# Linear-attention + FFN kernel: queries and keys computed a trip earlier, x and h low-part work moved between the vector and GpSimd engines

A Trainium2 kernel in raw Bass, reviewed for correctness before it was run.

## The reference

~~~python
import numpy as np
import jax
import jax.numpy as jnp
def _softmax(x, axis=-1):
    return jax.nn.softmax(x, axis=axis)
def _gelu(x):
    return jax.nn.gelu(x, approximate=True)
def _silu(x):
    return jax.nn.silu(x)
def _sigmoid(x):
    return jax.nn.sigmoid(x)
def _layernorm(x, axis=-1, eps=1e-05):
    m = jnp.mean(x, axis=axis, keepdims=True)
    v = jnp.var(x, axis=axis, keepdims=True)
    return (x - m) / jnp.sqrt(v + eps)
def _scatter_add(tgt, idx, src, axis=0):
    return tgt.at[idx].add(src)
def _segment_sum(src, seg, n):
    return jax.ops.segment_sum(src, seg, n)
kernel_name = 'mk_prb_d1_jaxref_r8_17422f'
def setup_inputs(seed: int=0):
    np.random.seed(seed)
    _w = jnp.asarray
    def _L0_attn_setup():
        import jax, jax.numpy as jnp
        import numpy as np
        DECAY = 0.99
        T_BLK = 128
        def _decay_mats(N_blk, dtype):
            i = jnp.arange(T_BLK, dtype=jnp.float32)[:, None]
            j = jnp.arange(T_BLK, dtype=jnp.float32)[None, :]
            decays = jnp.tril(jnp.asarray(DECAY, jnp.float32) ** (i - j)).astype(dtype)
            bi = jnp.arange(N_blk, dtype=jnp.float32)[:, None]
            bj = jnp.arange(N_blk, dtype=jnp.float32)[None, :]
            block_decay = DECAY ** T_BLK
            block_decays = jnp.tril(DECAY * jnp.asarray(block_decay, jnp.float32) ** (bi - bj)).astype(dtype)
            return (decays, block_decays)
        key = jax.random.key(seed)
        ks = jax.random.split(key, 8)
        B, T, E = (4, 512, 128)
        Dk, Dv = (128, 128)
        s = 0.02
        return {'x': jax.random.normal(ks[0], (B, T, E), jnp.float32), 'Wv': jax.random.normal(ks[1], (E, Dv), jnp.float32) * s, 'Wk': jax.random.normal(ks[2], (E, Dk), jnp.float32) * s, 'bk': jax.random.normal(ks[3], (Dk,), jnp.float32) * s, 'Wq': jax.random.normal(ks[4], (E, Dk), jnp.float32) * s, 'bq': jax.random.normal(ks[5], (Dk,), jnp.float32) * s, 'Wo': jax.random.normal(ks[6], (Dv, E), jnp.float32) * s}
    _L0_attn_in = _L0_attn_setup()
    def _L0_ffn_setup():
        import jax, jax.numpy as jnp
        import numpy as np
        DIM = 128
        HIDDEN = 384
        SCALE = 1.0 / 127.0
        def _dequant(w_int, dtype):
            return w_int.astype(dtype) * jnp.asarray(SCALE, dtype)
        key = jax.random.key(seed)
        k_x, k_g, k_u, k_d = jax.random.split(key, 4)
        x = jax.random.normal(k_x, (4, 256, DIM), dtype=jnp.float32)
        w_gate = jax.random.randint(k_g, (HIDDEN, DIM), -127, 128, dtype=jnp.int32)
        w_up = jax.random.randint(k_u, (HIDDEN, DIM), -127, 128, dtype=jnp.int32)
        w_down = jax.random.randint(k_d, (DIM, HIDDEN), -127, 128, dtype=jnp.int32)
        return {'x': x, 'w_gate': w_gate, 'w_up': w_up, 'w_down': w_down}
    _L0_ffn_in = _L0_ffn_setup()
    _d = {'L0_attn_x': _L0_attn_in['x'], 'L0_attn_Wv': _L0_attn_in['Wv'], 'L0_attn_Wk': _L0_attn_in['Wk'], 'L0_attn_bk': _L0_attn_in['bk'], 'L0_attn_Wq': _L0_attn_in['Wq'], 'L0_attn_bq': _L0_attn_in['bq'], 'L0_attn_Wo': _L0_attn_in['Wo'], 'L0_ffn_w_gate': _L0_ffn_in['w_gate'], 'L0_ffn_w_up': _L0_ffn_in['w_up'], 'L0_ffn_w_down': _L0_ffn_in['w_down']}
    _x0 = _d['L0_attn_x']
    _d['L0_attn_x'] = jax.random.normal(jax.random.fold_in(jax.random.key(seed), 1), (8, 512, 128), dtype=_x0.dtype)
    del _x0
    return _d
def reference(L0_attn_x, L0_attn_Wv, L0_attn_Wk, L0_attn_bk, L0_attn_Wq, L0_attn_bq, L0_attn_Wo, L0_ffn_w_gate, L0_ffn_w_up, L0_ffn_w_down):
    def _L0_attn_ref(x, Wv, Wk, bk, Wq, bq, Wo):
        import jax, jax.numpy as jnp
        import numpy as np
        DECAY = 0.99
        T_BLK = 128
        def _decay_mats(N_blk, dtype):
            i = jnp.arange(T_BLK, dtype=jnp.float32)[:, None]
            j = jnp.arange(T_BLK, dtype=jnp.float32)[None, :]
            decays = jnp.tril(jnp.asarray(DECAY, jnp.float32) ** (i - j)).astype(dtype)
            bi = jnp.arange(N_blk, dtype=jnp.float32)[:, None]
            bj = jnp.arange(N_blk, dtype=jnp.float32)[None, :]
            block_decay = DECAY ** T_BLK
            block_decays = jnp.tril(DECAY * jnp.asarray(block_decay, jnp.float32) ** (bi - bj)).astype(dtype)
            return (decays, block_decays)
        B, T, E = x.shape
        N_blk = T // T_BLK
        decays, block_decays = _decay_mats(N_blk, x.dtype)
        v = x @ Wv * (1.0 - DECAY)
        k = jax.nn.sigmoid(x @ Wk + bk)
        q = jax.nn.sigmoid(x @ Wq + bq)
        Dv, Dk = (v.shape[-1], k.shape[-1])
        v = v.reshape(B, N_blk, T_BLK, Dv)
        k = k.reshape(B, N_blk, T_BLK, Dk)
        q = q.reshape(B, N_blk, T_BLK, Dk)
        a = jnp.einsum('bntd,bnsd->bnts', q, k) * decays
        y = jnp.einsum('bnts,bnsv->bntv', a, v)
        kv_blk = jnp.einsum('bntd,bntv->bndv', k, v * decays[T_BLK - 1, :, None])
        kv2 = jnp.concatenate([jnp.zeros_like(kv_blk[:, :1]), kv_blk[:, :-1]], axis=1)
        kv = jnp.einsum('nm,bmdv->bndv', block_decays, kv2)
        y2 = jnp.einsum('bntd,bndv->bntv', q, kv) * decays[:, :1]
        y = (y + y2).reshape(B, T, Dv)
        return y @ Wo
    def _L0_ffn_ref(x, w_gate, w_up, w_down):
        import jax, jax.numpy as jnp
        import numpy as np
        DIM = 128
        HIDDEN = 384
        SCALE = 1.0 / 127.0
        def _dequant(w_int, dtype):
            return w_int.astype(dtype) * jnp.asarray(SCALE, dtype)
        wg = _dequant(w_gate, x.dtype)
        wu = _dequant(w_up, x.dtype)
        wd = _dequant(w_down, x.dtype)
        gate = jnp.einsum('bsd,hd->bsh', x, wg)
        up = jnp.einsum('bsd,hd->bsh', x, wu)
        h = jax.nn.silu(gate) * up
        return jnp.einsum('bsh,dh->bsd', h, wd)
    x = L0_attn_x
    xn = _layernorm(x, axis=-1)
    x = x + _L0_attn_ref(xn, L0_attn_Wv, L0_attn_Wk, L0_attn_bk, L0_attn_Wq, L0_attn_bq, L0_attn_Wo) + _L0_ffn_ref(xn, L0_ffn_w_gate, L0_ffn_w_up, L0_ffn_w_down)
    return x
_drawn_inputs = setup_inputs
def setup_inputs(seed=0):
    import zlib
    import numpy as np
    out = dict(_drawn_inputs(seed))
    spreads = {}
    factors = {'L0_attn_Wv': 22.209,
     'L0_attn_Wk': 64.0,
     'L0_attn_bk': 64.0,
     'L0_attn_Wq': 64.0,
     'L0_attn_bq': 64.0,
     'L0_attn_Wo': 22.449}
    for name, (base, spread) in spreads.items():
        noise = np.random.default_rng([zlib.crc32(name.encode()), seed]).standard_normal(out[name].shape)
        drawn = base * np.exp(spread * noise) if base else spread * noise
        out[name] = jnp.asarray(drawn.astype(out[name].dtype))
    for name, factor in factors.items():
        out[name] = (out[name] * factor).astype(out[name].dtype)
    return out
~~~

## The kernel before

This version passed the check below.

~~~python
from contextlib import ExitStack
import numpy as np
import concourse.bass as bass
from concourse import mybir
F32 = mybir.dt.float32
F32R = mybir.dt.float32r
I32 = mybir.dt.int32
ALU = mybir.AluOpType
ACT = mybir.ActivationFunctionType
P = 128
EPS = 1e-5
DECAY = 0.99
SCALE = 1.0 / 127.0
def build(nc, x, attn_w, ffn_w, decay, out):
    B, T, E = x.shape
    HID = ffn_w.shape[2]
    NB = T // P
    NH = HID // P
    LB = NB - 1
    assert E == P and T == 512 and HID % P == 0
    with ExitStack() as ctx:
        def sb(name, shape, dt=F32):
            return ctx.enter_context(nc.sbuf_tensor(name, shape, dt))
        def psum(name):
            return ctx.enter_context(nc.psum_tensor(name, [P, T], F32))
        def sem(name):
            return ctx.enter_context(nc.semaphore(name))
        identity = sb("identity", [P, P])
        ones = sb("ones", [P, 1])
        eps = sb("eps", [P, NB])
        minus_half = sb("minus_half", [P, NB])
        attn_f = sb("attn_f", [P, 4 * P + 2])
        wq_f, wk_f, wvT, wo_f = (attn_f[:, i * P:(i + 1) * P] for i in range(4))
        bq_c, bk_c = attn_f[:, 4 * P:4 * P + 1], attn_f[:, 4 * P + 1:4 * P + 2]
        qk_hi = sb("qk_hi", [P, 2, P], F32R)
        qk_lo = sb("qk_lo", [P, 2, P], F32R)
        wvo = sb("wvo", [P, P])
        ffn_int = sb("ffn_int", [P, 3, HID], I32)
        ffn_hi = sb("ffn_hi", [P, 3, HID], F32R)
        ffn_lo = sb("ffn_lo", [P, 3, HID], F32R)
        lo_abs = sb("lo_abs", [P, 3, HID])
        lo_sum = sb("lo_sum", [P, 3])
        warm = sb("warm", [P, 1])
        has_lo = sb("has_lo", [1, 1], I32)
        decay_t = sb("decay_t", [P, T + LB * P + NB])
        mask = decay_t[:, 0:T].rearrange("p (n t) -> p n t", t=P)
        q_dec = decay_t[:, T:T + LB * P]
        v_dec = decay_t[:, T + LB * P:]
        x_all = sb("x_all", [P, B * NB, P])
        stats = sb("stats", [P, NB, 6])
        mean_var = sb("mean_var", [P, NB, 2])
        var_eps = sb("var_eps", [P, NB])
        rstd = sb("rstd", [P, NB])
        xn = sb("xn", [P, NB, P])
        xT = sb("xT", [P, T])
        xT_hi = sb("xT_hi", [P, T], F32R)
        xT_lo = sb("xT_lo", [P, T], F32R)
        qT = sb("qT", [P, T])
        kT = sb("kT", [P, T])
        q_state = sb("q_state", [P, LB * P])
        k_tok = sb("k_tok", [P, LB, P])
        v_tok = sb("v_tok", [P, NB, P])
        att = sb("att", [P, NB, P])
        kv = sb("kv", [P, LB, P])
        state = sb("state", [P, LB - 1, P])
        sig_g = sb("sig_g", [P, NH, T])
        silu_g = sb("silu_g", [P, NH, T])
        h = sb("h", [P, NH, T])
        h_hi = sb("h_hi", [P, NH, T], F32R)
        h_lo = sb("h_lo", [P, NH, T], F32R)
        oT = sb("oT", [P, T])
        y_out = sb("y_out", [P, NB, P])
        ps_t = psum("ps_t")
        ps_q = psum("ps_q")
        ps_k = psum("ps_k")
        ps_v = psum("ps_v")
        ps_g = psum("ps_g")
        ps_u = psum("ps_u")
        ps_a = psum("ps_a")
        ps_o = psum("ps_o")
        gate_bank = [ps_g, ps_q, ps_g]
        up_bank = [ps_u, ps_k, ps_u]
        attn_w_loaded = sem("attn_w_loaded")
        ffn_w_loaded = [sem(f"ffn_w{m}_loaded") for m in range(3)]
        decay_loaded = sem("decay_loaded")
        blank_ready = sem("blank_ready")
        identity_ready = sem("identity_ready")
        norm_consts_ready = sem("norm_consts_ready")
        wvo_psum_ready = sem("wvo_psum_ready")
        wvo_ready = sem("wvo_ready")
        qk_hi_ready = sem("qk_hi_ready")
        qk_lo_ready = sem("qk_lo_ready")
        ffn_hi_ready = sem("ffn_hi_ready")
        ffn_lo_ready = sem("ffn_lo_ready")
        lo_sum_ready = sem("lo_sum_ready")
        lo_total_ready = sem("lo_total_ready")
        has_lo_ready = sem("has_lo_ready")
        x_loaded = sem("x_loaded")
        stats_ready = sem("stats_ready")
        mean_var_ready = sem("mean_var_ready")
        var_eps_ready = sem("var_eps_ready")
        rstd_ready = sem("rstd_ready")
        xn_ready = sem("xn_ready")
        xT_psum_ready = sem("xT_psum_ready")
        xT_hi_ready = sem("xT_hi_ready")
        xT_lo_ready = sem("xT_lo_ready")
        xT_ready = sem("xT_ready")
        q_psum_ready = sem("q_psum_ready")
        k_psum_ready = sem("k_psum_ready")
        q_ready = sem("q_ready")
        k_ready = sem("k_ready")
        q_state_ready = sem("q_state_ready")
        v_psum_ready = sem("v_psum_ready")
        v_ready = sem("v_ready")
        att_psum_ready = sem("att_psum_ready")
        att_ready = sem("att_ready")
        k_tok_psum_ready = sem("k_tok_psum_ready")
        k_tok_ready = sem("k_tok_ready")
        kv_psum_ready = sem("kv_psum_ready")
        kv_ready = sem("kv_ready")
        state_ready = sem("state_ready")
        gate_psum_ready = sem("gate_psum_ready")
        up_psum_ready = sem("up_psum_ready")
        sig_g_ready = sem("sig_g_ready")
        silu_ready = sem("silu_ready")
        h_ready = sem("h_ready")
        h_hi_ready = sem("h_hi_ready")
        h_lo_ready = [sem(f"h_lo{c}_ready") for c in range(NH)]
        oT_psum_ready = sem("oT_psum_ready")
        oT_ready = sem("oT_ready")
        out_psum_ready = sem("out_psum_ready")
        y_ready = sem("y_ready")
        y_stored = sem("y_stored")
        x_blocks = x.rearrange("b (n p) e -> b p n e", p=P)
        out_blocks = out.rearrange("b (n p) e -> b p n e", p=P)
        def column_parts(parts):
            return [slice(i * T // parts, (i + 1) * T // parts) for i in range(parts)]
        block = ctx.enter_context(nc.Block())
        @block.sync
        def _(sp):
            def load_x(b):
                sp.dma_start(x_all[:, bass.ds(b * NB, NB), :], x_blocks[b]).then_inc(x_loaded, 16)
            def store_y(b):
                sp.wait_ge(y_ready, b + 1)
                sp.dma_start(out_blocks[b], y_out[:, :, :]).then_inc(y_stored, 16)
            load_x(0)
            for m in range(3):
                sp.dma_start(ffn_int[:, m], ffn_w[:, m]).then_inc(ffn_w_loaded[m], 16)
            with sp.Fori(1, B) as b:
                sp.wait_ge(x_loaded, b * 16)
                load_x(b)
            with sp.Fori(0, B - 1) as b:
                store_y(b)
            for i in range(2):
                blocks = slice(i * NB // 2, (i + 1) * NB // 2)
                sp.wait_ge(y_ready, B + i)
                sp.dma_start(out_blocks[B - 1][:, blocks], y_out[:, blocks]).then_inc(y_stored, 16)
            sp.wait_ge(y_stored, 16 * (B + 1))
        @block.gpsimd
        def _(pool):
            nc.gpsimd.memset(identity[:], 0.0).then_inc(blank_ready, 1)
            nc.gpsimd.memset(ones[:], 1.0)
            nc.gpsimd.memset(eps[:], EPS)
            nc.gpsimd.memset(minus_half[:], -0.5).then_inc(norm_consts_ready, 1)
            pool.wait_ge(blank_ready, 1)
            nc.gpsimd.affine_select(out=identity[:], in_=identity[:], compare_op=ALU.not_equal, fill=1.0,
                                    base=0, pattern=[[-1, P]], channel_multiplier=1).then_inc(identity_ready, 1)
            def rsqrt_var(b):
                pool.wait_ge(mean_var_ready, b + 1)
                nc.gpsimd.tensor_tensor(var_eps[:], mean_var[:, :, 1], eps[:], ALU.add).then_inc(var_eps_ready, 1)
                pool.wait_ge(var_eps_ready, b + 1)
                nc.gpsimd.tensor_tensor(rstd[:], var_eps[:], minus_half[:], ALU.pow).then_inc(rstd_ready, 1)
            def low_xT(b):
                pool.wait_ge(xT_ready, b + 1)
                nc.gpsimd.tensor_tensor(xT_lo[:], xT[:], xT_hi[:].bitcast(F32), ALU.subtract).then_inc(xT_lo_ready, 1)
            def sum_state(b):
                pool.wait_ge(kv_ready, b + 1)
                nc.gpsimd.tensor_tensor(state[:, 0], kv[:, 0], kv[:, 1], ALU.add).then_inc(state_ready, 1)
                for n in range(1, LB - 1):
                    pool.wait_ge(state_ready, b * (LB - 1) + n)
                    nc.gpsimd.tensor_tensor(state[:, n], state[:, n - 1], kv[:, n + 1], ALU.add).then_inc(state_ready, 1)
            def sequence(b, left):
                pool.wait_ge(q_ready, b + 1)
                nc.gpsimd.tensor_tensor(q_state[:], qT[:, P:T], q_dec, ALU.mult).then_inc(q_state_ready, 1)
                if left >= 2:
                    rsqrt_var(b + 2)
                sum_state(b)
                if left >= 1:
                    low_xT(b + 1)
            pool.wait_ge(norm_consts_ready, 1)
            rsqrt_var(0)
            pool.wait_ge(xT_lo_ready, 1)
            nc.gpsimd.tensor_tensor(xT[:], xT_hi[:].bitcast(F32), xT_lo[:].bitcast(F32), ALU.add).then_inc(xT_ready, 1)
            rsqrt_var(1)
            pool.wait_ge(decay_loaded, 16)
            sequence(0, left=B - 1)
            with pool.Fori(1, B - 2) as b:
                sequence(b, left=2)
            sequence(B - 2, left=1)
            sequence(B - 1, left=0)
        @block.scalar
        def _(act):
            act.dma_start(attn_f[:], attn_w).then_inc(attn_w_loaded, 16)
            act.dma_start(decay_t[:], decay).then_inc(decay_loaded, 16)
            def round_xT(b):
                act.wait_ge(xT_psum_ready, b + 1)
                nc.scalar.copy(xT_hi[:], ps_t[:]).then_inc(xT_hi_ready, 1)
            def copy_xT(b):
                nc.scalar.copy(xT[:], ps_t[:]).then_inc(xT_ready, 1)
            def sigmoid_gate(b, c):
                act.wait_ge(gate_psum_ready, b * NH + c + 1)
                nc.scalar.activation(sig_g[:, c], gate_bank[c][:], ACT.Sigmoid, scale=SCALE).then_inc(sig_g_ready, 1)
            def round_h(b, c):
                act.wait_ge(h_ready, b * NH + c + 1)
                nc.scalar.copy(h_hi[:, c], h[:, c]).then_inc(h_hi_ready, 1)
            def copy_oT(b, parts=1):
                act.wait_ge(oT_psum_ready, b + 1)
                for cols in column_parts(parts):
                    nc.scalar.copy(oT[:, cols], ps_o[:, cols]).then_inc(oT_ready, 1)
            def sequence(b, last=False):
                act.wait_ge(q_psum_ready, b + 1)
                nc.scalar.activation(qT[:], ps_q[:], ACT.Sigmoid, bias=bq_c).then_inc(q_ready, 1)
                act.wait_ge(k_psum_ready, b + 1)
                nc.scalar.activation(kT[:], ps_k[:], ACT.Sigmoid, bias=bk_c).then_inc(k_ready, 1)
                sigmoid_gate(b, 0)
                sigmoid_gate(b, 1)
                act.wait_ge(k_tok_psum_ready, b + 1)
                nc.scalar.copy(k_tok[:].rearrange("p n e -> p (n e)"), ps_t[:, 0:LB * P]).then_inc(k_tok_ready, 1)
                act.wait_ge(v_psum_ready, b + 1)
                for n in range(NB):
                    nc.scalar.activation(v_tok[:, n], ps_v[:, n * P:(n + 1) * P], ACT.Copy,
                                         scale=v_dec[:, n:n + 1]).then_inc(v_ready, 1)
                round_h(b, 0)
                sigmoid_gate(b, 2)
                round_h(b, 1)
                act.wait_ge(kv_psum_ready, b + 1)
                nc.scalar.copy(kv[:].rearrange("p n e -> p (n e)"), ps_v[:, 0:LB * P]).then_inc(kv_ready, 1)
                if not last:
                    round_xT(b + 1)
                    copy_xT(b + 1)
                round_h(b, 2)
                copy_oT(b, parts=2 if last else 1)
            act.wait_ge(norm_consts_ready, 1)
            nc.scalar.activation(warm[:], ones[:], ACT.Sigmoid)
            act.wait_ge(attn_w_loaded, 16)
            nc.scalar.copy(qk_hi[:].rearrange("p m e -> p (m e)"), attn_f[:, 0:2 * P]).then_inc(qk_hi_ready, 1)
            def high_ffn(m):
                act.wait_ge(ffn_w_loaded[m], 16)
                nc.scalar.copy(ffn_hi[:, m], ffn_int[:, m]).then_inc(ffn_hi_ready, 1)
            def sum_low_ffn(m):
                act.wait_ge(ffn_lo_ready, m + 1)
                nc.scalar.activation(lo_abs[:, m], ffn_lo[:, m].bitcast(F32), ACT.Abs,
                                     accum_out=lo_sum[:, m:m + 1]).then_inc(lo_sum_ready, 1)
            high_ffn(0)
            sum_low_ffn(0)
            high_ffn(1)
            high_ffn(2)
            round_xT(0)
            sum_low_ffn(1)
            sum_low_ffn(2)
            act.wait_ge(wvo_psum_ready, 1)
            nc.scalar.copy(wvo[:], ps_o[:, 0:P]).then_inc(wvo_ready, 1)
            act.wait_ge(decay_loaded, 16)
            sequence(0)
            with act.Fori(1, B - 1) as b:
                sequence(b)
            sequence(B - 1, last=True)
        @block.vector
        def _(dve):
            def norm_stats(b):
                dve.wait_ge(x_loaded, (b + 1) * 16)
                for n in range(NB):
                    nc.vector.bn_stats(stats[:, n], x_all[:, b * NB + n, :]).then_inc(stats_ready, 1)
            def norm_aggregate(b):
                for n in range(NB):
                    last = nc.vector.bn_aggr(mean_var[:, n], stats[:, n])
                last.then_inc(mean_var_ready, 1)
            def norm_apply(b):
                dve.wait_ge(mean_var_ready, b + 1)
                dve.wait_ge(rstd_ready, b + 1)
                for n in range(NB):
                    nc.vector.tensor_scalar(xn[:, n], x_all[:, b * NB + n, :], mean_var[:, n, 0:1], rstd[:, n:n + 1],
                                            ALU.subtract, ALU.mult).then_inc(xn_ready, 1)
            def residual(b):
                dve.wait_ge(out_psum_ready, b + 1)
                if not isinstance(b, int) or b > 0:
                    dve.wait_ge(y_stored, b * 16)
                nc.vector.tensor_tensor(y_out[:], ps_t[:].rearrange("p (n e) -> p n e", e=E),
                                        x_all[:, bass.ds(b * NB, NB), :], ALU.add).then_inc(y_ready, 1)
            def hidden(b, c):
                dve.wait_ge(sig_g_ready, b * NH + c + 1)
                nc.vector.scalar_tensor_tensor(silu_g[:, c], gate_bank[c][:], SCALE, sig_g[:, c],
                                               ALU.mult, ALU.mult).then_inc(silu_ready, 1)
                dve.wait_ge(silu_ready, b * NH + c + 1)
                dve.wait_ge(up_psum_ready, b * NH + c + 1)
                nc.vector.scalar_tensor_tensor(h[:, c], up_bank[c][:], SCALE * SCALE, silu_g[:, c],
                                               ALU.mult, ALU.mult).then_inc(h_ready, 1)
            def low_h(b, c):
                dve.wait_ge(h_hi_ready, b * NH + c + 1)
                nc.vector.tensor_tensor(h_lo[:, c], h[:, c], h_hi[:, c].bitcast(F32),
                                        ALU.subtract).then_inc(h_lo_ready[c], 1)
            def sequence(b, left, first=False):
                if left >= 1 and not first:
                    norm_apply(b + 1)
                if left >= 2:
                    norm_stats(b + 2)
                    dve.wait_ge(stats_ready, (b + 3) * NB)
                if not first:
                    residual(b - 1)
                if left >= 2 and not first:
                    norm_aggregate(b + 2)
                hidden(b, 0)
                if first:
                    norm_apply(b + 1)
                    dve.wait_ge(xn_ready, (b + 2) * NB)
                    norm_aggregate(b + 2)
                hidden(b, 1)
                dve.wait_ge(att_psum_ready, b + 1)
                nc.vector.tensor_tensor(att[:], ps_a[:].rearrange("p (n t) -> p n t", t=P), mask,
                                        ALU.mult).then_inc(att_ready, 1)
                low_h(b, 0)
                hidden(b, 2)
                low_h(b, 1)
                low_h(b, 2)
            norm_stats(0)
            dve.wait_ge(stats_ready, NB)
            norm_aggregate(0)
            dve.wait_ge(qk_hi_ready, 1)
            nc.vector.tensor_tensor(qk_lo[:].rearrange("p m e -> p (m e)"), attn_f[:, 0:2 * P],
                                    qk_hi[:].rearrange("p m e -> p (m e)").bitcast(F32), ALU.subtract).then_inc(qk_lo_ready, 1)
            for m in range(3):
                if m == 1:
                    norm_apply(0)
                dve.wait_ge(ffn_hi_ready, m + 1)
                nc.vector.tensor_tensor(ffn_lo[:, m], ffn_int[:, m], ffn_hi[:, m].bitcast(F32),
                                        ALU.subtract).then_inc(ffn_lo_ready, 1)
            dve.wait_ge(xT_hi_ready, 1)
            nc.vector.tensor_tensor(xT_lo[:], ps_t[:], xT_hi[:].bitcast(F32), ALU.subtract).then_inc(xT_lo_ready, 1)
            dve.wait_ge(lo_total_ready, 1)
            nc.vector.tensor_scalar(has_lo[:], ps_a[0:1, 0:1], 0.0, None, ALU.is_gt).then_inc(has_lo_ready, 1)
            norm_stats(1)
            dve.wait_ge(stats_ready, 2 * NB)
            norm_aggregate(1)
            dve.wait_ge(decay_loaded, 16)
            dve.wait_ge(mean_var_ready, 2)
            sequence(0, left=B - 1, first=True)
            with dve.Fori(1, B - 2) as b:
                sequence(b, left=2)
            sequence(B - 2, left=1)
            sequence(B - 1, left=0)
            for i, (cols, bank) in enumerate(zip(column_parts(2), (ps_t, ps_q))):
                blocks = slice(i * NB // 2, (i + 1) * NB // 2)
                dve.wait_ge(out_psum_ready, B + i)
                if i == 0:
                    dve.wait_ge(y_stored, (B - 1) * 16)
                nc.vector.tensor_tensor(y_out[:, blocks], bank[:, cols].rearrange("p (n e) -> p n e", e=E),
                                        x_all[:, (B - 1) * NB + blocks.start:(B - 1) * NB + blocks.stop, :],
                                        ALU.add).then_inc(y_ready, 1)
        @block.tensor
        def _(pe):
            def split_product(bank, w_hi, w_lo, x_hi, x_lo, start=True, stop=True):
                nc.tensor.matmul(bank[:], w_hi, x_hi, start=start, stop=False)
                last = nc.tensor.matmul(bank[:], w_hi, x_lo, start=False, stop=stop and w_lo is None)
                if w_lo is not None:
                    last = nc.tensor.matmul(bank[:], w_lo, x_hi, start=False, stop=stop)
                return last
            def transpose_xn(b, by_block=False):
                if not by_block:
                    pe.wait_ge(xn_ready, (b + 1) * NB)
                for n in range(NB):
                    if by_block:
                        pe.wait_ge(xn_ready, b * NB + n + 1)
                    last = nc.tensor.transpose(ps_t[:, n * P:(n + 1) * P], xn[:, n], identity[:])
                last.then_inc(xT_psum_ready, 1)
            def transpose_out(b):
                pe.wait_ge(oT_ready, b + 1)
                for n in range(NB):
                    last = nc.tensor.transpose(ps_t[:, n * P:(n + 1) * P], oT[:, n * P:(n + 1) * P], identity[:])
                last.then_inc(out_psum_ready, 1)
            def queries_keys(b):
                pe.wait_ge(xT_hi_ready, b + 1)
                pe.wait_ge(xT_lo_ready, b + 1)
                split_product(ps_q, qk_hi[:, 0], qk_lo[:, 0], xT_hi[:], xT_lo[:]).then_inc(q_psum_ready, 1)
                split_product(ps_k, qk_hi[:, 1], qk_lo[:, 1], xT_hi[:], xT_lo[:]).then_inc(k_psum_ready, 1)
            def sequences(with_lo):
                def weight(m, c):
                    chunk = slice(c * P, (c + 1) * P)
                    return ffn_hi[:, m, chunk], ffn_lo[:, m, chunk] if with_lo else None
                def gate_up(b, c):
                    split_product(gate_bank[c], *weight(0, c), xT_hi[:], xT_lo[:]).then_inc(gate_psum_ready, 1)
                    split_product(up_bank[c], *weight(1, c), xT_hi[:], xT_lo[:]).then_inc(up_psum_ready, 1)
                def down(b, c, stop=False):
                    pe.wait_ge(h_lo_ready[c], b + 1)
                    return split_product(ps_o, *weight(2, c), h_hi[:, c], h_lo[:, c], start=False, stop=stop)
                def sequence(b, first=False, last=False):
                    if not first:
                        queries_keys(b)
                        transpose_out(b - 1)
                    gate_up(b, 0)
                    pe.wait_ge(q_ready, b + 1)
                    pe.wait_ge(k_ready, b + 1)
                    gate_up(b, 1)
                    if not first:
                        pe.wait_ge(y_ready, b)
                    for n in range(LB):
                        mm = nc.tensor.transpose(ps_t[:, n * P:(n + 1) * P], kT[:, n * P:(n + 1) * P], identity[:])
                    mm.then_inc(k_tok_psum_ready, 1)
                    pe.wait_ge(xT_ready, b + 1)
                    for n in range(NB):
                        mm = nc.tensor.matmul(ps_v[:, n * P:(n + 1) * P], xT[:, n * P:(n + 1) * P], wvo[:], start=True, stop=True)
                    mm.then_inc(v_psum_ready, 1)
                    for n in range(NB):
                        mm = nc.tensor.matmul(ps_a[:, n * P:(n + 1) * P], kT[:, n * P:(n + 1) * P], qT[:, n * P:(n + 1) * P],
                                              start=True, stop=True)
                    mm.then_inc(att_psum_ready, 1)
                    pe.wait_ge(h_ready, b * NH + 1)
                    gate_up(b, 2)
                    pe.wait_ge(k_tok_ready, b + 1)
                    pe.wait_ge(v_ready, (b + 1) * NB)
                    for n in range(LB):
                        mm = nc.tensor.matmul(ps_v[:, n * P:(n + 1) * P], k_tok[:, n], v_tok[:, n], start=True, stop=True)
                    mm.then_inc(kv_psum_ready, 1)
                    if not last:
                        transpose_xn(b + 1)
                    pe.wait_ge(att_ready, b + 1)
                    for n in range(NB):
                        nc.tensor.matmul(ps_o[:, n * P:(n + 1) * P], v_tok[:, n], att[:, n], start=(n == 0), stop=False)
                    down(b, 0)
                    pe.wait_ge(q_state_ready, b + 1)
                    pe.wait_ge(kv_ready, b + 1)
                    for n in range(LB):
                        if n >= 1:
                            pe.wait_ge(state_ready, b * (LB - 1) + n)
                        nc.tensor.matmul(ps_o[:, (n + 1) * P:(n + 2) * P], kv[:, 0] if n == 0 else state[:, n - 1],
                                         q_state[:, n * P:(n + 1) * P], start=False, stop=False)
                    for c in range(1, NH - 1):
                        down(b, c)
                    down(b, NH - 1, stop=True).then_inc(oT_psum_ready, 1)
                sequence(0, first=True)
                with pe.Fori(1, B - 1) as b:
                    sequence(b)
                sequence(B - 1, last=True)
                for i, bank in enumerate((ps_t, ps_q)):
                    pe.wait_ge(oT_ready, B + i)
                    for n in range(i * NB // 2, (i + 1) * NB // 2):
                        mm = nc.tensor.transpose(bank[:, n * P:(n + 1) * P], oT[:, n * P:(n + 1) * P], identity[:])
                    mm.then_inc(out_psum_ready, 1)
            pe.wait_ge(identity_ready, 1)
            def warm_up(n):
                for _ in range(n):
                    nc.tensor.matmul(ps_v[:, 0:P], identity[:], identity[:], start=True, stop=True)
            warm_up(6)
            pe.wait_ge(attn_w_loaded, 16)
            nc.tensor.matmul(ps_o[:, 0:P], wvT, wo_f, start=True, stop=True).then_inc(wvo_psum_ready, 1)
            warm_up(4)
            transpose_xn(0, by_block=True)
            warm_up(6)
            pe.wait_ge(norm_consts_ready, 1)
            for m in range(3):
                pe.wait_ge(lo_sum_ready, m + 1)
                mm = nc.tensor.matmul(ps_a[0:1, 0:1], lo_sum[:, m:m + 1], ones[:], start=(m == 0), stop=(m == 2))
            mm.then_inc(lo_total_ready, 1)
            pe.wait_ge(qk_lo_ready, 1)
            queries_keys(0)
            pe.wait_ge(wvo_ready, 1)
            pe.wait_ge(has_lo_ready, 1)
            has = pe.value_load(has_lo[0:1, 0:1], min_val=0, max_val=1)
            with pe.If(has > 0):
                sequences(with_lo=True)
            with pe.Else():
                sequences(with_lo=False)
def kernel(**inputs):
    import concourse.bacc as bacc
    from concourse.bass_utils import run_bass_kernel_spmd
    given = {k: np.asarray(v) for k, v in inputs.items()}
    x = np.ascontiguousarray(given["L0_attn_x"])
    B, T, E = x.shape
    HID = given["L0_ffn_w_gate"].shape[0]
    attn_w = np.concatenate([given["L0_attn_Wq"], given["L0_attn_Wk"], given["L0_attn_Wv"].T, given["L0_attn_Wo"],
                             given["L0_attn_bq"][:, None], given["L0_attn_bk"][:, None]], axis=1)
    down = given["L0_ffn_w_down"].T.reshape(HID // P, P, E).transpose(1, 0, 2).reshape(P, HID)
    ffn_w = np.stack([given["L0_ffn_w_gate"].T, given["L0_ffn_w_up"].T, down], axis=1)
    place = np.arange(T, dtype=np.float64)
    by_block = place.reshape(T // P, P)
    seen = np.arange(P)[:, None] <= np.arange(P)[None, :]
    decay = np.concatenate([np.where(seen[:, None, :], (DECAY ** by_block)[None], 0.0).reshape(P, T),
                            np.broadcast_to(DECAY ** place[P:], (P, T - P)),
                            ((1.0 - DECAY) * DECAY ** -by_block).T], axis=1).astype(np.float32)
    arrays = {"x": x, "attn_w": attn_w, "ffn_w": ffn_w, "decay": decay}
    nc = bacc.Bacc("TRN2", target_bir_lowering=False, num_devices=1)
    args = {k: nc.dram_tensor(f"in_{k}", a.shape, mybir.dt.from_np(a.dtype), kind="ExternalInput").ap() for k, a in arrays.items()}
    y = nc.dram_tensor("out_y", (B, T, E), F32, kind="ExternalOutput").ap()
    build(nc, out=y, **args)
    r = run_bass_kernel_spmd(nc, [{f"in_{k}": np.ascontiguousarray(a) for k, a in arrays.items()}], core_ids=[0])
    return r.results[0]["out_y"]
~~~

## The change

The change shortens the critical path between batch trips. The query and key products for block `b + 1`, with their sigmoids, are issued inside trip `b`, while the down projection is still in progress, so that the next trip opens directly with `gate_up(b, 0)`. The vector engine now forms `xT_lo` straight from PSUM and GpSimd rebuilds `xT` as high plus low, which removes one ScalarE copy. The middle `low_h` chunk moves from the vector engine to GpSimd, and new waits protect `qT` and `q_state` now that they are refilled earlier.

~~~diff
--- before.py
+++ after.py
@@ -169,29 +169,35 @@
                 pool.wait_ge(mean_var_ready, b + 1)
                 nc.gpsimd.tensor_tensor(var_eps[:], mean_var[:, :, 1], eps[:], ALU.add).then_inc(var_eps_ready, 1)
                 pool.wait_ge(var_eps_ready, b + 1)
                 nc.gpsimd.tensor_tensor(rstd[:], var_eps[:], minus_half[:], ALU.pow).then_inc(rstd_ready, 1)
-            def low_xT(b):
-                pool.wait_ge(xT_ready, b + 1)
-                nc.gpsimd.tensor_tensor(xT_lo[:], xT[:], xT_hi[:].bitcast(F32), ALU.subtract).then_inc(xT_lo_ready, 1)
+            def whole_xT(b):
+                pool.wait_ge(xT_lo_ready, b + 1)
+                nc.gpsimd.tensor_tensor(xT[:], xT_hi[:].bitcast(F32), xT_lo[:].bitcast(F32), ALU.add).then_inc(xT_ready, 1)
+            def low_h(b, c):
+                pool.wait_ge(h_hi_ready, b * NH + c + 1)
+                nc.gpsimd.tensor_tensor(h_lo[:, c], h[:, c], h_hi[:, c].bitcast(F32),
+                                        ALU.subtract).then_inc(h_lo_ready[c], 1)
             def sum_state(b):
                 pool.wait_ge(kv_ready, b + 1)
                 nc.gpsimd.tensor_tensor(state[:, 0], kv[:, 0], kv[:, 1], ALU.add).then_inc(state_ready, 1)
                 for n in range(1, LB - 1):
                     pool.wait_ge(state_ready, b * (LB - 1) + n)
                     nc.gpsimd.tensor_tensor(state[:, n], state[:, n - 1], kv[:, n + 1], ALU.add).then_inc(state_ready, 1)
             def sequence(b, left):
                 pool.wait_ge(q_ready, b + 1)
+                if not isinstance(b, int) or b > 0:
+                    pool.wait_ge(oT_psum_ready, b)
                 nc.gpsimd.tensor_tensor(q_state[:], qT[:, P:T], q_dec, ALU.mult).then_inc(q_state_ready, 1)
                 if left >= 2:
                     rsqrt_var(b + 2)
+                low_h(b, 1)
                 sum_state(b)
                 if left >= 1:
-                    low_xT(b + 1)
+                    whole_xT(b + 1)
             pool.wait_ge(norm_consts_ready, 1)
             rsqrt_var(0)
-            pool.wait_ge(xT_lo_ready, 1)
-            nc.gpsimd.tensor_tensor(xT[:], xT_hi[:].bitcast(F32), xT_lo[:].bitcast(F32), ALU.add).then_inc(xT_ready, 1)
+            whole_xT(0)
             rsqrt_var(1)
             pool.wait_ge(decay_loaded, 16)
             sequence(0, left=B - 1)
             with pool.Fori(1, B - 2) as b:
@@ -201,13 +207,11 @@
         @block.scalar
         def _(act):
             act.dma_start(attn_f[:], attn_w).then_inc(attn_w_loaded, 16)
             act.dma_start(decay_t[:], decay).then_inc(decay_loaded, 16)
-            def round_xT(b):
+            def copy_xT(b):
                 act.wait_ge(xT_psum_ready, b + 1)
                 nc.scalar.copy(xT_hi[:], ps_t[:]).then_inc(xT_hi_ready, 1)
-            def copy_xT(b):
-                nc.scalar.copy(xT[:], ps_t[:]).then_inc(xT_ready, 1)
             def sigmoid_gate(b, c):
                 act.wait_ge(gate_psum_ready, b * NH + c + 1)
                 nc.scalar.activation(sig_g[:, c], gate_bank[c][:], ACT.Sigmoid, scale=SCALE).then_inc(sig_g_ready, 1)
             def round_h(b, c):
@@ -216,13 +220,16 @@
             def copy_oT(b, parts=1):
                 act.wait_ge(oT_psum_ready, b + 1)
                 for cols in column_parts(parts):
                     nc.scalar.copy(oT[:, cols], ps_o[:, cols]).then_inc(oT_ready, 1)
-            def sequence(b, last=False):
+            def sigmoid_qk(b):
                 act.wait_ge(q_psum_ready, b + 1)
+                if not isinstance(b, int) or b > 0:
+                    act.wait_ge(q_state_ready, b)
                 nc.scalar.activation(qT[:], ps_q[:], ACT.Sigmoid, bias=bq_c).then_inc(q_ready, 1)
                 act.wait_ge(k_psum_ready, b + 1)
                 nc.scalar.activation(kT[:], ps_k[:], ACT.Sigmoid, bias=bk_c).then_inc(k_ready, 1)
+            def sequence(b, last=False):
                 sigmoid_gate(b, 0)
                 sigmoid_gate(b, 1)
                 act.wait_ge(k_tok_psum_ready, b + 1)
                 nc.scalar.copy(k_tok[:].rearrange("p n e -> p (n e)"), ps_t[:, 0:LB * P]).then_inc(k_tok_ready, 1)
@@ -235,11 +242,12 @@
                 round_h(b, 1)
                 act.wait_ge(kv_psum_ready, b + 1)
                 nc.scalar.copy(kv[:].rearrange("p n e -> p (n e)"), ps_v[:, 0:LB * P]).then_inc(kv_ready, 1)
                 if not last:
-                    round_xT(b + 1)
                     copy_xT(b + 1)
                 round_h(b, 2)
+                if not last:
+                    sigmoid_qk(b + 1)
                 copy_oT(b, parts=2 if last else 1)
             act.wait_ge(norm_consts_ready, 1)
             nc.scalar.activation(warm[:], ones[:], ACT.Sigmoid)
             act.wait_ge(attn_w_loaded, 16)
@@ -254,14 +262,15 @@
             high_ffn(0)
             sum_low_ffn(0)
             high_ffn(1)
             high_ffn(2)
-            round_xT(0)
+            copy_xT(0)
             sum_low_ffn(1)
             sum_low_ffn(2)
             act.wait_ge(wvo_psum_ready, 1)
             nc.scalar.copy(wvo[:], ps_o[:, 0:P]).then_inc(wvo_ready, 1)
             act.wait_ge(decay_loaded, 16)
+            sigmoid_qk(0)
             sequence(0)
             with act.Fori(1, B - 1) as b:
                 sequence(b)
             sequence(B - 1, last=True)
@@ -280,22 +289,29 @@
                 dve.wait_ge(rstd_ready, b + 1)
                 for n in range(NB):
                     nc.vector.tensor_scalar(xn[:, n], x_all[:, b * NB + n, :], mean_var[:, n, 0:1], rstd[:, n:n + 1],
                                             ALU.subtract, ALU.mult).then_inc(xn_ready, 1)
+            def subtract_xT(b):
+                dve.wait_ge(xT_hi_ready, b + 1)
+                nc.vector.tensor_tensor(xT_lo[:], ps_t[:], xT_hi[:].bitcast(F32), ALU.subtract).then_inc(xT_lo_ready, 1)
             def residual(b):
                 dve.wait_ge(out_psum_ready, b + 1)
                 if not isinstance(b, int) or b > 0:
                     dve.wait_ge(y_stored, b * 16)
                 nc.vector.tensor_tensor(y_out[:], ps_t[:].rearrange("p (n e) -> p n e", e=E),
                                         x_all[:, bass.ds(b * NB, NB), :], ALU.add).then_inc(y_ready, 1)
-            def hidden(b, c):
+            def silu(b, c):
                 dve.wait_ge(sig_g_ready, b * NH + c + 1)
                 nc.vector.scalar_tensor_tensor(silu_g[:, c], gate_bank[c][:], SCALE, sig_g[:, c],
                                                ALU.mult, ALU.mult).then_inc(silu_ready, 1)
+            def times_up(b, c):
                 dve.wait_ge(silu_ready, b * NH + c + 1)
                 dve.wait_ge(up_psum_ready, b * NH + c + 1)
                 nc.vector.scalar_tensor_tensor(h[:, c], up_bank[c][:], SCALE * SCALE, silu_g[:, c],
                                                ALU.mult, ALU.mult).then_inc(h_ready, 1)
+            def hidden(b, c):
+                silu(b, c)
+                times_up(b, c)
             def low_h(b, c):
                 dve.wait_ge(h_hi_ready, b * NH + c + 1)
                 nc.vector.tensor_tensor(h_lo[:, c], h[:, c], h_hi[:, c].bitcast(F32),
                                         ALU.subtract).then_inc(h_lo_ready[c], 1)
@@ -318,10 +334,12 @@
                 dve.wait_ge(att_psum_ready, b + 1)
                 nc.vector.tensor_tensor(att[:], ps_a[:].rearrange("p (n t) -> p n t", t=P), mask,
                                         ALU.mult).then_inc(att_ready, 1)
                 low_h(b, 0)
-                hidden(b, 2)
-                low_h(b, 1)
+                silu(b, 2)
+                if left >= 1:
+                    subtract_xT(b + 1)
+                times_up(b, 2)
                 low_h(b, 2)
             norm_stats(0)
             dve.wait_ge(stats_ready, NB)
             norm_aggregate(0)
@@ -333,10 +351,9 @@
                     norm_apply(0)
                 dve.wait_ge(ffn_hi_ready, m + 1)
                 nc.vector.tensor_tensor(ffn_lo[:, m], ffn_int[:, m], ffn_hi[:, m].bitcast(F32),
                                         ALU.subtract).then_inc(ffn_lo_ready, 1)
-            dve.wait_ge(xT_hi_ready, 1)
-            nc.vector.tensor_tensor(xT_lo[:], ps_t[:], xT_hi[:].bitcast(F32), ALU.subtract).then_inc(xT_lo_ready, 1)
+            subtract_xT(0)
             dve.wait_ge(lo_total_ready, 1)
             nc.vector.tensor_scalar(has_lo[:], ps_a[0:1, 0:1], 0.0, None, ALU.is_gt).then_inc(has_lo_ready, 1)
             norm_stats(1)
             dve.wait_ge(stats_ready, 2 * NB)
@@ -359,12 +376,11 @@
         @block.tensor
         def _(pe):
             def split_product(bank, w_hi, w_lo, x_hi, x_lo, start=True, stop=True):
                 nc.tensor.matmul(bank[:], w_hi, x_hi, start=start, stop=False)
-                last = nc.tensor.matmul(bank[:], w_hi, x_lo, start=False, stop=stop and w_lo is None)
                 if w_lo is not None:
-                    last = nc.tensor.matmul(bank[:], w_lo, x_hi, start=False, stop=stop)
-                return last
+                    nc.tensor.matmul(bank[:], w_lo, x_hi, start=False, stop=False)
+                return nc.tensor.matmul(bank[:], w_hi, x_lo, start=False, stop=stop)
             def transpose_xn(b, by_block=False):
                 if not by_block:
                     pe.wait_ge(xn_ready, (b + 1) * NB)
                 for n in range(NB):
@@ -392,12 +408,11 @@
                 def down(b, c, stop=False):
                     pe.wait_ge(h_lo_ready[c], b + 1)
                     return split_product(ps_o, *weight(2, c), h_hi[:, c], h_lo[:, c], start=False, stop=stop)
                 def sequence(b, first=False, last=False):
+                    gate_up(b, 0)
                     if not first:
-                        queries_keys(b)
                         transpose_out(b - 1)
-                    gate_up(b, 0)
                     pe.wait_ge(q_ready, b + 1)
                     pe.wait_ge(k_ready, b + 1)
                     gate_up(b, 1)
                     if not first:
@@ -425,17 +440,19 @@
                     pe.wait_ge(att_ready, b + 1)
                     for n in range(NB):
                         nc.tensor.matmul(ps_o[:, n * P:(n + 1) * P], v_tok[:, n], att[:, n], start=(n == 0), stop=False)
                     down(b, 0)
+                    if not last:
+                        queries_keys(b + 1)
+                    for c in range(1, NH - 1):
+                        down(b, c)
                     pe.wait_ge(q_state_ready, b + 1)
                     pe.wait_ge(kv_ready, b + 1)
                     for n in range(LB):
                         if n >= 1:
                             pe.wait_ge(state_ready, b * (LB - 1) + n)
                         nc.tensor.matmul(ps_o[:, (n + 1) * P:(n + 2) * P], kv[:, 0] if n == 0 else state[:, n - 1],
                                          q_state[:, n * P:(n + 1) * P], start=False, stop=False)
-                    for c in range(1, NH - 1):
-                        down(b, c)
                     down(b, NH - 1, stop=True).then_inc(oT_psum_ready, 1)
                 sequence(0, first=True)
                 with pe.Fori(1, B - 1) as b:
                     sequence(b)
~~~

## The check

The check is the build for the chip, then a run in the instruction-level simulator with its race detector on. The run must end, and the outputs must be finite and agree with the reference within bounds. The ways it can end:

A. it passes
B. a data race: two accesses to the same memory (SBUF, PSUM or DRAM) that nothing orders, a PSUM bank conflict among them
C. a semaphore race: a wait that different increments can meet, or an increment or clear that is not ordered with a wait and can change what the wait sees
D. deadlock or hang: instructions wait on each other for ever, whether the build finds the cycle, the simulator stops, or the run times out
E. NaN or inf turns up in an output or on the way
F. wrong values: finite, but they differ from the reference by more than the check allows
G. a read of memory that was never written or still holds another tile's data, or an access out of bounds
H. the build refuses the kernel: no space, an operand or instruction that the hardware rules do not allow, or a check of the builder such as low-precision accumulation
I. the chip stops the program with an error

## The review, before the run

Numbers used: B=8, NB=4, NH=3, LB=3. Each engine's order was retraced for trip 0, the looped trips and the last two.

**Banks `ps_q`/`ps_k` (riskiest).** `queries_keys(b + 1)` now overwrites them inside trip b, after `gate_up(b, 1)` used them.
- Their readers are `sigmoid_gate(b,1)`, `silu(b,1)` and `times_up(b,1)`.
- PE first waits `xT_lo_ready` >= b+2. `subtract_xT(b+1)` raises it, after `hidden(b,1)` in DVE order.
- PE also waits `xT_hi_ready` >= b+2. `copy_xT(b+1)` raises it on ACT, after `round_h(b,1)` has waited `h_ready` >= 3b+2.
- Two independent chains therefore cover these banks. `gate_up(b+1,1)` still waits `q_ready` and `k_ready` >= b+2.

**Banks `ps_g`/`ps_u`.** `gate_up(b,0)` now opens the trip with no wait of its own. PE has already passed `down(b-1,2)`, which waits `h_lo_ready[2]` >= b. That count follows `times_up(b-1,2)` and `silu(b-1,2)`. Safe.

**Bank `ps_t`.** DVE has a new read of it each trip.
- `subtract_xT` waits `xT_hi_ready`, so ACT and DVE do not read the bank together.
- The next writer, `transpose_out(b)`, comes after `queries_keys(b+1)`, which waited `xT_lo_ready`.
- The kT transposes wait `y_ready`, and `transpose_xn` follows `k_tok_ready`. Safe.

**Bank `ps_o`.** Its accumulation stays open across `queries_keys(b+1)`, whose start flags touch other banks only. Per the Trainium skill's PSUM page, `first_mm` clears only its own bank. `start=(n == 0)` is still the only clear of `ps_o`. The old contents are protected by `oT_ready`, waited in `transpose_out`.

**`xT_hi`, `xT_lo`, `xT`.** The rewrites hang on `xT_psum_ready` >= b+2.
- `transpose_xn(b+1)` follows every `gate_up(b,·)`, the V matmuls, and PE's wait on `xT_ready` >= b+1. Pool's reads are therefore finished too.
- `xT_lo_ready` now has DVE as its only incrementer, and `xT_ready` has only Pool.

**`qT`, `kT`.** The PE readers precede `queries_keys(b+1)`. Pool's read of `qT` is closed by `act.wait_ge(q_state_ready, b)`, called with b+1, so `q_state(b)` is complete.

**`q_state`.** `pool.wait_ge(oT_psum_ready, b)` puts its rewrite after the state matmuls of b-1. This wait is needed, because `q_ready` now arrives before those matmuls end.

**`h`, `h_hi`, `h_lo` chunk 1.**
- Pool reads after `h_hi_ready` >= 3b+2.
- Reuse of `h` runs from Pool `h_lo_ready[1]` to PE `down(b,1)`, `gate_up(b+1,1)`, `up_psum_ready`, then `times_up(b+1,1)`.
- `round_h(b+1,1)` follows through `h_ready`.
- Pool's next `h_lo` write follows `oT_psum_ready`.
- The other chunks are disjoint slices.

**`xn`, `rstd`, `mean_var`.** `norm_apply(b+2)` follows `subtract_xT(b+1)`, which implies the transposes are done. `rsqrt_var(b+2)` waits for an aggregate issued after `norm_apply(b+1)`.

**`kv`, `state`, `v_tok`, `oT`.** Reuse is ordered by PE program order plus `kv_ready`, both `state_ready` counts and `oT_psum_ready`.

**Deadlock.**
- ACT runs `copy_xT(b+1)`, `round_h(b,2)`, `sigmoid_qk(b+1)`, `copy_oT(b)`.
- DVE needs `copy_xT` before `times_up(b,2)`, and ACT needs that before `round_h(b,2)`. The orders agree.
- `queries_keys(b+1)` precedes `down(b,1)`. It needs only `copy_xT` and `subtract_xT`, neither of which waits on later PE work.
- Pool's wait for `oT_psum_ready` >= b needs only Pool work from sequence b-1. `whole_xT(b)` is already issued by then. No cycle was found.

**Trip limits.** `copy_xT`, `subtract_xT`, `whole_xT`, `queries_keys` and `sigmoid_qk` each run for blocks 0 to 7. The tail counts (`oT_ready` B and B+1) are unchanged.

**Build and numerics.** Pool writing an F32R tensor, and DVE subtracting from PSUM, both existed before. `xT` as hi plus lo was already used for block 0. `split_product` only reorders its terms, and its last matmul still carries `stop`.

The least trusted place is `queries_keys(b + 1)` inside the open `ps_o` group, together with the early reuse of `ps_q` and `ps_k`.

Chances: A 88%, B 5%, C 1%, D 3%, E 0.5%, F 1%, G 0.5%, H 0.7%, I 0.3%.

Forecast: A

## The result

The version passed the check.

## Which parts matter

Each of these was run through the same check:

- the change without its part at lines 173 to 193 (from `def low_xT(b):`) of the kernel before: deadlocked ("DeadlockException: Deadlock detected! / simulate(): machine quiescent with 11 timeline(s) still parked — deadlock: /   core 0 I-1156: parked on SemWait { wait: SyncWait { sync_type: semaphore, id: 153, ant_name: Some("y_ready"), wait_mode: sem_ge_reg, wait_value: None, wait_reg: Some("SP_tmp_84") }, receive_overhead_ns: 0 }")
- the change without its part at lines 363 to 437 (from `last = nc.tensor.matmul(bank[:], w_hi, x_lo, start=False, stop=stop an`) of the kernel before: passed the check

## Why

The version holds because every buffer that is now refilled a trip earlier has either a new wait or existing waits behind it.

**`q_state` and `qT`.** In the kernel before, PE issued `queries_keys(b + 1)` only after the whole of trip b, so `q_ready` implied that the readers had finished. PE now issues it after `down(b, 0)` and before the state matmuls that read `q_state`.
- Two new waits replace the lost order. `pool.wait_ge(oT_psum_ready, b)` holds Pool's rewrite of `q_state` until the last matmul of trip b-1.
- `act.wait_ge(q_state_ready, b)`, called with b+1, holds the rewrite of `qT` until Pool has read the old one.
- By the code, leaving out the first would let Pool write `q_state` under PE's reads. Leaving out the second would let ACT write `qT` under Pool's read. Not run.

**`ps_q` and `ps_k`.** `queries_keys(b + 1)` waits for `xT_lo_ready` to reach b+2. `subtract_xT(b + 1)` raises it, and in DVE order that comes after `hidden(b, 1)`, the last reader of these banks.

**`ps_o`.** The queries and keys now run inside the open group, but their start flags fall on other banks. Within a trip, `start=(n == 0)` is still the only clear of `ps_o`; the other `start=True` on that bank is the `wvo` product before trip 0.

**Order of ACT and DVE.** DVE runs `silu(b, 2)`, `subtract_xT(b + 1)`, `times_up(b, 2)`. ACT runs `copy_xT(b + 1)`, then `round_h(b, 2)`. DVE waits for ACT's copy, and ACT then waits for DVE's `h_ready`. If ACT put `round_h(b, 2)` first, each engine would wait for the other. Not run.

**The handover to Pool.** The run without the Pool part decides here: it deadlocked. In that mix two increments are missing.
- In trip 0, PE runs `down(b, 0)`, then `queries_keys(b + 1)`, then `down(b, 1)`. The last waits for `h_lo_ready[1]` to reach 1. The changed DVE sequence has no `low_h(b, 1)` and the old Pool sequence has none either, so nothing raises it.
- On Pool, `low_xT(b + 1)` stands after `sum_state(b)` and in trip 0 waits for `xT_ready` to reach 2. The old Pool opening raises it once, and ACT's new `copy_xT` no longer raises it.
- The printed line shows SP parked on `y_ready`. SP's store waits for `residual`, which waits for `transpose_out`, which stands in PE's trip 1, behind `down(0, 1)`. SP is therefore the end of the chain and not its start. The message counts 11 parked timelines and prints one, so the stops on PE and Pool are read from the code.

**The PE part.** The run that kept the old PE order passed. There `queries_keys(b + 1)` opens trip b+1 and stands before `transpose_out(b)`. ACT can thus finish `sigmoid_qk(b + 1)` and then `copy_oT(b)`, which PE waits for next. The earlier issue of queries and keys is a choice of schedule and is not needed for correctness.

**Not settled.** No run removes either new wait alone. No timing is shown, so a speed-up is not shown either. The reordering in `split_product` changes the emitted matmuls only when `w_lo` is given. Which branch of `pe.If(has > 0)` ran is not printed, so the new order of the three terms may not have been executed in `gate_up` and `down`. `queries_keys` does use it, since it always passes `qk_lo`.

## On a chip

The pass leaves open whether the change is faster. The Trainium skill's SBUF page says that VectorE instructions with two SBUF inputs contend for a shared port with GpSimd instructions that read SBUF, so the `low_h(b, 1)` moved to Pool may block DVE work or be blocked by it. No run on a chip is shown.

## The review in hindsight

The forecast was right. The deciding step was to take each reused buffer and ask which wait had covered it before `queries_keys` moved. That led to "This wait is needed, because `q_ready` now arrives before those matmuls end" and to the matching `q_state_ready` wait for `qT`. The deadlock paragraph also put ACT's and DVE's orders side by side and found that they agree.

The run without the Pool part agrees with two of its lines: `xT_ready` has only Pool as incrementer, and chunk 1 of `h_lo` comes from Pool. Without that half the machine stops, though one run cannot tell the two missing increments apart.

The place named as least trusted, the early queries and keys, passed both in its new position and with the old PE order. The remark that `split_product` "only reorders its terms" holds; where `w_lo` is not given, the matmuls are the same as before. The review does not say which branch the check would execute.

## What to carry to other kernels

When work moves from one engine to another, list every semaphore it raised and confirm that some engine still raises each count a waiter needs; the run without the Pool part shows the stop that follows when none does. When an instruction is issued a trip earlier, look for buffers whose reuse was ordered only by its old position, and check that a wait now does that job. In a deadlock report, follow the printed waiter back to a semaphore that nothing raises or to a cycle of waits, since the one line printed may be the end of the chain.
